# A change to a kernel

A Trainium2 kernel in raw Bass. Each change is traced through the code before it is run; then its result is given, and at the end why.

## The inputs

From the reference program:

~~~python
kernel_name = 'mk_rec_standalone_d1_rec_r8_ae1014'
_drawn_inputs = setup_inputs
def setup_inputs(seed: int=0):
    np.random.seed(seed)
    _w = jnp.asarray
    def _rec_inputs():
        import jax
        import jax.numpy as jnp
        _rk = jax.random.key(seed)
        r_x0 = -0.000520686 + 1.00062 * jax.random.normal(jax.random.fold_in(_rk, 1), (2048, 32, 32), jnp.float32)
        return r_x0
    r_x0 = _rec_inputs()
    def _L0_rec_setup():
        import jax, jax.numpy as jnp
        import numpy as np
        B, M, D = (256, 32, 32)
        H1, H2 = (128, 64)
        def _cin_layer(x0, x, kernel):
            m = x0.shape[1]
            h_prev = x.shape[1]
            W = kernel.reshape(m, h_prev, kernel.shape[1])
            return jnp.einsum('bmd,bhd,mho->bod', x0, x, W)
        key = jax.random.key(seed)
        ks = jax.random.split(key, 5)
        x0 = jax.random.normal(ks[0], (B, M, D), dtype=jnp.float32)
        k1 = jax.random.normal(ks[1], (M * M, M), dtype=jnp.float32) * 0.05
        k2 = jax.random.normal(ks[2], (M * M, H1), dtype=jnp.float32) * 0.05
        k3 = jax.random.normal(ks[3], (M * H1, H2), dtype=jnp.float32) * 0.05
        kf = jax.random.normal(ks[4], (M + H1 + H2, 1), dtype=jnp.float32) * 0.05
        return {'x0': x0, 'k1': k1, 'k2': k2, 'k3': k3, 'kf': kf}
    _L0_rec_all = _L0_rec_setup()
    _L0_rec_in = {k: v for k, v in _L0_rec_all.items() if k in ('k1', 'k2', 'k3', 'kf')}
    del _L0_rec_all
    return {'r_x0': r_x0, 'L0_rec_k1': _L0_rec_in['k1'], 'L0_rec_k2': _L0_rec_in['k2'], 'L0_rec_k3': _L0_rec_in['k3'], 'L0_rec_kf': _L0_rec_in['kf']}
def setup_inputs(seed=0):
    import zlib
    import numpy as np
    out = dict(_drawn_inputs(seed))
    spreads = {}
    factors = {}
    for name, (base, spread) in spreads.items():
        noise = np.random.default_rng([zlib.crc32(name.encode()), seed]).standard_normal(out[name].shape)
        drawn = base * np.exp(spread * noise) if base else spread * noise
        out[name] = jnp.asarray(drawn.astype(out[name].dtype))
    for name, factor in factors.items():
        out[name] = (out[name] * factor).astype(out[name].dtype)
    return out
~~~

## The kernel

This version passes the check below.

~~~python
from contextlib import ExitStack
import numpy as np
import concourse.bass as bass
from concourse import mybir
F32 = mybir.dt.float32
BF16 = mybir.dt.bfloat16
ALU = mybir.AluOpType
ACT = mybir.ActivationFunctionType
AX = mybir.AxisListType
B, M, D = 2048, 32, 32
H1, H2 = 128, 64
G = M
Q = 4
P = Q * M
CHUNK = 512
CHUNKS = 4
SLAB = CHUNKS * CHUNK
SLABS = B * D // SLAB
PAIR = SLAB // 2
BCH = CHUNK // D
WRAP = 2 * M - 1
NBUF = 4
PARTS = 3
K3_PARTS = 2
ZERO, A, B_, C = (0, 0), (9, 2), (6, 6), (7, 8)
UV, UW, VW, WW = range(4)
TILES = 4
FIRST = {UV: (ZERO, A), UW: (ZERO, B_), VW: (A, C), WW: (B_, C)}
SECOND = {UW: (ZERO, C), VW: (A, B_)}
HALFWAY = slice((Q - 1) * M, P)
ORDERS = (FIRST, {t: pair[::-1] for t, pair in FIRST.items()})
FEATS = slice(0, (Q - 1) * M)
KZ, KF2, KF1, PICK, FOLD = (slice(*ends) for ends in (
    (0, 4 * M), (4 * M, 4 * M + 1), (4 * M + 1, 4 * M + 2), (4 * M + 2, 8 * M + 2), (8 * M + 2, 9 * M + 2)))
def index(pair, q, i):
    return tuple((i + first + step * q) % M for first, step in pair)
def rows_of_tables():
    orders = [[index(FIRST[t], q, i) for q in range(Q) for i in range(M)] for t in range(TILES)]
    rows = [[a * M + c for a, c in o] for o in orders] + [[c * M + a for a, c in o] for o in orders]
    return np.array(rows + [[(p % M) * (M + 1) for p in range(P)]])
def selections():
    pick = np.zeros((M, Q, M), np.float32)
    fold = np.zeros((Q, M, M), np.float32)
    home, fix = {}, np.zeros((P, 2, 2, P), np.float32)
    for q in range(Q):
        for i in range(M):
            for m in index((B_, C), q, i):
                pick[m, q, i] += 1
                fold[q, i, m] -= 1
            for n, t in enumerate((UV, WW)):
                home[frozenset(index(FIRST[t], q, i))] = (n, q * M + i)
    for source, t in enumerate((UW, VW)):
        for q in range(Q):
            for i in range(M):
                n, row = home[frozenset(index(SECOND[t], q, i))]
                fix[q * M + i, n, source, row] += (1, 0.5)[n]
    return (np.tile(pick.reshape(M, P), (CHUNKS, 1)),
            fix.reshape(P, 4 * P), fold.reshape(P, M))
def small(kf, pick, fold):
    kz = np.zeros((P, FOLD.stop), np.float32)
    kz[0:H2, M] = kz[H2:, M + 1] = kf[M + H1:, 0]
    kz[:, 2 * M:KZ.stop] = np.tile(np.eye(M, dtype=np.float32), (Q, 2))
    kz[:, KF2] = kf[M:M + H1]
    kz[:, KF1] = np.tile(kf[0:M], (Q, 1))
    kz[:, PICK] = pick
    kz[:, FOLD] = fold
    return kz
def wait(engine, semaphore, value):
    if not isinstance(value, int) or value > 0:
        engine.wait_ge(semaphore, value)
def cin_kernel(nc, u_rows, v_rows, x_chunks, k1g, k2t, k3p, kz, fixes, out):
    with ExitStack() as ctx:
        def sb(name, shape, dt=F32):
            return ctx.enter_context(nc.sbuf_tensor(name, shape, dt))
        def pb(name, shape):
            return ctx.enter_context(nc.psum_tensor(name, shape, F32))
        def sem(name):
            return ctx.enter_context(nc.semaphore(name))
        us = [sb(f"u_{n}", [P, SLAB]) for n in range(NBUF)]
        vs = [sb(f"v_{n}", [P, SLAB]) for n in range(NBUF)]
        xc = [sb(f"xc_{n}", [P, CHUNK]) for n in range(NBUF)]
        split = [sb(f"split_{p}", [P, PARTS, CHUNK], BF16) for p in range(2)]
        low = [sb(f"low_{p}", [P, CHUNK]) for p in range(2)]
        feat = [sb(f"feat_{p}", [P, SLAB]) for p in range(2)]
        prod = [sb(f"prod_{p}", [P, TILES, SLAB]) for p in range(2)]
        xsb = [sb(f"xsb_{p}", [P, CHUNK]) for p in range(2)]
        xy = [sb(f"xy_{p}", [P, CHUNK]) for p in range(2)]
        k3s = us[NBUF - 1][:].rearrange("p (k h) -> p k h", h=H1)
        k2s = vs[NBUF - 1][:, 0:M * G]
        kzs = sb("kzs", [P, FOLD.stop])
        tt = prod[1][:, UW:, :].rearrange("p t n -> p (t n)")[:, 0:(M + WRAP) * 2 * M]
        t_places = tt.rearrange("p (c a) -> p c a", a=2 * M)
        vts = sb("vts", [P, H1])
        idle = sb("idle", [P, CHUNK], BF16)
        vk = sb("vk", [H1, 2 * M])
        k1s = sb("k1s", [P, 2 * TILES + 1, G])
        w = sb("w", [P, TILES, 2 * G])
        wf = sb("wf", [P, G])
        kf1 = kzs[:, KF1]
        picks = sb("picks", [P, P], BF16)
        fixs = sb("fixs", [P, 4 * P])
        ones = sb("ones", [P, CHUNKS])
        sums = sb("sums", [P, SLABS * BCH])
        result = sb("result", [CHUNKS, SLABS * BCH])
        acc = [[pb(f"acc_{p}_{h}", [P, CHUNK]) for h in range(2)] for p in range(2)]
        rot = pb("rot", [P, SLAB])
        vt_ps, v_ps, t_ps = acc[0][1][:, 0:H1], acc[1][1][:, 0:WRAP], acc[0][0]
        sum_ps = acc[1][1][:, P:2 * P].rearrange("p (t g) -> p t g", g=G)
        fixes_ps = acc[1][0][:, P:P + 4 * G].rearrange("p (n g) -> p n g", g=2 * G)
        fold_ps = [acc[1][0][0:M, 2 * G:3 * G], acc[1][1][2 * M:3 * M, 2 * G:3 * G]]
        rest_ps = acc[1][1][2 * M:, 2 * G:3 * G]
        k2_in, kz_in, k3_in = sem("k2_in"), sem("kz_in"), [sem(f"k3_in{n}") for n in range(K3_PARTS)]
        fix_in, k1_in = sem("fix_in"), sem("k1_in")
        first_in = [[sem(f"first_in{s}{half}") for half in range(2)] for s in range(2)]
        uv_in = [sem(f"uv_in{n}") for n in range(NBUF)]
        xc_in = [sem(f"xc_in{n}") for n in range(NBUF)]
        stored = sem("stored")
        idle_ready, ones_ready = sem("idle_ready"), sem("ones_ready")
        tt_cleared, wf_cleared = sem("tt_cleared"), sem("wf_cleared")
        vt_ready, vts_ready, v_done, v_ready = (sem(n) for n in ("vt_ready", "vts_ready", "v_done", "v_ready"))
        t_ready, tt_ready, sum_ready = sem("t_ready"), [sem(f"tt_ready{n}") for n in range(2)], sem("sum_ready")
        w_ready = [sem(f"w_ready{h}") for h in range(2)]
        fix_ready, fixed = sem("fix_ready"), sem("fixed")
        fold_ready = [sem(f"fold_ready{h}") for h in range(2)]
        wf_ready = [sem(f"wf_ready{h}") for h in range(2)]
        picks_ready = sem("picks_ready")
        high_ready, mid_ready = sem("high_ready"), sem("mid_ready")
        low_ready, split_ready = sem("low_ready"), sem("split_ready")
        first_split = sem("first_split")
        rot_ready = sem("rot_ready")
        uv_ready = sem("uv_ready")
        squares_ready = sem("squares_ready")
        products_ready = sem("products_ready")
        feat_ready = sem("feat_ready")
        first_feat = sem("first_feat")
        taken = sem("taken")
        acc_ready = sem("acc_ready")
        x1_ready = sem("x1_ready")
        x1_copied = sem("x1_copied")
        xy_ready = sem("xy_ready")
        sums_ready = sem("sums_ready")
        logits_ready, result_ready = sem("logits_ready"), [sem(f"result_ready{n}") for n in range(2)]
        block = ctx.enter_context(nc.Block())
        def rows_of(x, s, rows, columns, first=0, width=None):
            return bass.AP(tensor=x.tensor, offset=s * (P * columns) + first,
                           ap=[[columns, rows], [1, width or columns]])
        def diagonal(pair, q, turn):
            (c, dc), (a, da) = pair
            at = ((0 if turn else M) + c + dc * q) * 2 * M + a + da * q
            return tt[:, at:at + (M - 1) * (2 * M + 1) + 1:2 * M + 1]
        def place_t(copy, tiles, ready):
            for j in tiles:
                copy(t_places[quad(j), M + j:2 * M:Q, :], t_ps[quad(j), :].rearrange("p (c a) -> p c a", a=2 * M)
                     ).then_inc(ready, 1)
        def await_read(engine, it, n):
            if n % 2:
                engine.wait_ge(taken, 2 * it + (n + 1) // 2)
            else:
                wait(engine, acc_ready, NBUF * it + n)
        def pair(n):
            return slice(n * PAIR, (n + 1) * PAIR)
        def chunk(c):
            return slice(c * CHUNK, (c + 1) * CHUNK)
        def quad(c):
            return slice(c * M, (c + 1) * M)
        K3_COUNT = M // 2 // K3_PARTS
        LOGIT_PARTS = [(0, SLABS - 1), (SLABS - 1, SLABS)]
        @block.sync
        def _(sp):
            def load_xc(s, n):
                sp.dma_start(xc[n][:], rows_of(x_chunks, s, P, CHUNK)).then_inc(xc_in[n], 16)
            def load(s, n):
                sp.dma_start(us[n][:], rows_of(u_rows, s, P, SLAB)).then_inc(uv_in[n], 16)
                sp.dma_start(vs[n][:], rows_of(v_rows, s, P, SLAB)).then_inc(uv_in[n], 16)
            def load_halves(s, half):
                for r, x in ((us, u_rows), (vs, v_rows)):
                    sp.dma_start(r[s][:, pair(half)], rows_of(x, s, P, SLAB, half * PAIR, PAIR)
                                 ).then_inc(first_in[s][half], 16)
            for n in range(K3_PARTS):
                ks = slice(n * K3_COUNT, (n + 1) * K3_COUNT)
                sp.dma_start(k3s[:, ks, :], k3p[:, ks, :]).then_inc(k3_in[n], 16)
            load_xc(0, 0)
            sp.dma_start(k2s, k2t).then_inc(k2_in, 16)
            sp.dma_start(k1s[:], k1g).then_inc(k1_in, 16)
            load_halves(0, 1)
            sp.dma_start(fixs[:], fixes).then_inc(fix_in, 16)
            load_xc(1, 1)
            load_halves(0, 0)
            load_xc(2, 2)
            load_halves(1, 1)
            load_halves(1, 0)
            load_xc(3, 3)
            load(2, 2)
            sp.wait_ge(t_ready, 1)
            load(3, 3)
            def fetch(s, n):
                if isinstance(s, int) and s == NBUF:
                    sp.wait_ge(first_split, 1)
                else:
                    sp.wait_ge(split_ready, s - NBUF)
                load_xc(s, n)
                read = 4 * (s - NBUF + 1)
                sp.wait_ge(uv_ready, read)
                sp.wait_ge(products_ready, read)
                if isinstance(s, int) and s == NBUF:
                    sp.wait_ge(first_feat, 2)
                else:
                    sp.wait_ge(feat_ready, s - NBUF)
                load(s, n)
            for n in range(NBUF):
                fetch(NBUF + n, n)
            with sp.Fori(2, SLABS // NBUF) as it:
                for n in range(NBUF):
                    fetch(NBUF * it + n, n)
            for n, (s0, s1) in enumerate(LOGIT_PARTS):
                sp.wait_ge(result_ready[n], 1)
                sp.dma_start(bass.AP(tensor=out.tensor, offset=s0 * CHUNKS * BCH,
                                     ap=[[BCH, CHUNKS], [CHUNKS * BCH, s1 - s0], [1, BCH]]),
                             result[:, s0 * BCH:s1 * BCH].rearrange("c (s n) -> c s n", n=BCH)).then_inc(stored, 16)
            sp.wait_ge(stored, 32)
        @block.scalar
        def _(act):
            def square_w(s, p, n):
                nc.scalar.activation(prod[p][:, WW, pair(n)], rot[:, pair(n)], ACT.Square).then_inc(squares_ready, 1)
            def square_fields(s, p, n):
                wait(act, acc_ready, s - 1)
                nc.scalar.activation(feat[p][FEATS, :], us[n][FEATS, :], ACT.Square)
            def copy_fields(p, n):
                nc.scalar.copy(feat[p][quad(3), :], us[n][quad(3), :]).then_inc(feat_ready, 1)
            def square_half(half):
                act.wait_ge(first_in[0][half], 32)
                nc.scalar.activation(feat[0][FEATS, pair(half)], us[0][FEATS, pair(half)], ACT.Square)
            def copy_half(half):
                nc.scalar.copy(feat[0][quad(3), pair(half)], us[0][quad(3), pair(half)]).then_inc(first_feat, 1)
            def split_high(s, p, n):
                wait(act, rot_ready, s - 1)
                nc.scalar.activation(split[p][:, 0, :], xc[n][:], ACT.Copy).then_inc(high_ready, 1)
            def split_mid(s, p):
                act.wait_ge(low_ready, s + 1)
                nc.scalar.activation(split[p][:, 1, :], low[p][:], ACT.Copy).then_inc(mid_ready, 1)
            def take_x1(s, p):
                act.wait_ge(x1_ready, s + 1)
                wait(act, xy_ready, s - 1)
                nc.scalar.copy(xsb[p][:], acc[p][0][:]).then_inc(x1_copied, 1)
            act.dma_start(kzs[:], kz).then_inc(kz_in, 16)
            act.wait_ge(xc_in[0], 16)
            split_high(0, 0, 0)
            split_mid(0, 0)
            act.wait_ge(t_ready, 1)
            act.wait_ge(tt_cleared, 1)
            place_t(nc.scalar.copy, range(1, Q), tt_ready[1])
            act.wait_ge(rot_ready, 1)
            square_w(0, 0, 0)
            act.wait_ge(xc_in[1], 16)
            split_high(1, 1, 1)
            act.wait_ge(sum_ready, 1)
            nc.scalar.copy(w[:, :, G:2 * G], sum_ps).then_inc(w_ready[1], 1)
            act.wait_ge(products_ready, 2)
            square_w(0, 0, 1)
            split_mid(1, 1)
            square_half(1)
            copy_half(1)
            act.wait_ge(xc_in[2], 16)
            split_high(2, 0, 2)
            square_half(0)
            act.wait_ge(rot_ready, 2)
            square_w(1, 1, 0)
            split_mid(2, 0)
            copy_half(0)
            act.wait_ge(products_ready, 6)
            square_w(1, 1, 1)
            for half in range(2):
                act.wait_ge(first_in[1][half], 32)
            square_fields(1, 1, 1)
            def step(it, n):
                s = NBUF * it + n
                p, q = n % 2, (n + 1) % 2
                take_x1(s - 1, q)
                if not isinstance(s, int) or s + 1 < SLABS:
                    act.wait_ge(rot_ready, s + 2)
                    await_read(act, it, n)
                    square_w(s + 1, q, 0)
                    m, turn = (n + 1) % NBUF, it + (n + 1) // NBUF
                    wait(act, uv_in[m], 32 * turn + (32 if m > 1 else 0))
                    if not isinstance(s, int) or s < SLABS - 2:
                        after = (n + 2) % NBUF
                        act.wait_ge(xc_in[after], 16 * (it + (n + 2) // NBUF + 1))
                        split_high(s + 2, p, after)
                    if isinstance(s, int) and s == 1:
                        copy_fields(1, 1)
                        split_mid(3, 1)
                    square_fields(s + 1, q, m)
                    if n % 2 == 0:
                        copy_fields(q, m)
                    act.wait_ge(products_ready, 4 * (s + 1) + 2)
                    square_w(s + 1, q, 1)
                    if not isinstance(s, int) or 1 < s < SLABS - 2:
                        split_mid(s + 2, p)
                    if n % 2:
                        copy_fields(q, m)
            for n in range(1, NBUF):
                step(0, n)
            with act.Fori(1, SLABS // NBUF - 1) as it:
                for n in range(NBUF):
                    step(it, n)
            for n in range(NBUF):
                step(SLABS // NBUF - 1, n)
            take_x1(SLABS - 1, (SLABS - 1) % 2)
            s0, s1 = LOGIT_PARTS[0]
            act.wait_ge(logits_ready, 1)
            nc.scalar.copy(result[:, s0 * BCH:s1 * BCH], rot[0:CHUNKS, s0 * BCH:s1 * BCH]).then_inc(result_ready[0], 1)
        @block.gpsimd
        def _(pool):
            def multiply_uv(p, n, half):
                nc.gpsimd.tensor_tensor(prod[p][:, UV, pair(half)], us[n][:, pair(half)], vs[n][:, pair(half)],
                                        ALU.mult).then_inc(uv_ready, 2)
            def split_low(s, p, n):
                pool.wait_ge(high_ready, s + 1)
                nc.gpsimd.tensor_tensor(low[p][:], xc[n][:], split[p][:, 0, :], ALU.subtract).then_inc(low_ready, 1)
            def split_last(s, p):
                pool.wait_ge(mid_ready, s + 1)
                nc.gpsimd.tensor_tensor(split[p][:, 2, :], low[p][:], split[p][:, 1, :], ALU.subtract
                                        ).then_inc(split_ready, 1)
            nc.gpsimd.memset(tt, 0.0).then_inc(tt_cleared, 1)
            pool.wait_ge(k1_in, 16)
            nc.gpsimd.tensor_tensor(w[:, :, 0:G], k1s[:, 0:TILES, :], k1s[:, TILES:2 * TILES, :], ALU.add
                                    ).then_inc(w_ready[0], 1)
            for half in (1, 0):
                pool.wait_ge(first_in[0][half], 32)
                multiply_uv(0, 0, half)
                if half == 1:
                    split_low(1, 1, 1)
                    split_last(1, 1)
            split_low(2, 0, 2)
            def step(it, n):
                s = NBUF * it + n
                if isinstance(s, int) and s + 1 == SLABS:
                    return
                m, turn = (n + 1) % NBUF, it + (n + 1) // NBUF
                wait(pool, uv_in[m], 32 * turn + (32 if m > 1 else 0))
                await_read(pool, it, n)
                for half in (1, 0):
                    if isinstance(s, int) and s == 0:
                        pool.wait_ge(first_in[1][half], 32)
                    multiply_uv((n + 1) % 2, m, half)
                    if isinstance(s, int) and s == 0:
                        if half == 1:
                            split_last(2, 0)
                    elif half == 1 and (not isinstance(s, int) or s < SLABS - 2):
                        split_low(s + 2, n % 2, (n + 2) % NBUF)
                if not isinstance(s, int) or 1 <= s < SLABS - 2:
                    split_last(s + 2, n % 2)
            for n in range(NBUF):
                step(0, n)
            with pool.Fori(1, SLABS // NBUF - 1) as it:
                for n in range(NBUF):
                    step(it, n)
            for n in range(NBUF):
                step(SLABS // NBUF - 1, n)
        @block.vector
        def _(dve):
            nc.vector.memset(idle[:], 0.0).then_inc(idle_ready, 1)
            nc.vector.memset(wf[:], 0.0).then_inc(wf_cleared, 1)
            nc.vector.memset(ones[:], 0.0).then_inc(ones_ready, 1)
            dve.wait_ge(ones_ready, 1)
            for c in range(CHUNKS):
                nc.vector.memset(ones[quad(c), c:c + 1], 1.0).then_inc(ones_ready, 1)
            dve.wait_ge(kz_in, 16)
            nc.vector.tensor_copy(vk[:, WRAP:], kzs[:, KF2]).then_inc(v_ready, 1)
            nc.vector.tensor_copy(picks[:], kzs[:, PICK]).then_inc(picks_ready, 1)
            def split_low(s):
                dve.wait_ge(high_ready, s + 1)
                nc.vector.tensor_tensor(low[s][:], xc[s][:], split[s][:, 0, :], ALU.subtract).then_inc(low_ready, 1)
            def split_last(s):
                dve.wait_ge(mid_ready, s + 1)
                nc.vector.tensor_tensor(split[s][:, 2, :], low[s][:], split[s][:, 1, :], ALU.subtract
                                        ).then_inc(first_split, 1)
            split_low(0)
            dve.wait_ge(vt_ready, 1)
            nc.vector.tensor_copy(vts[:], vt_ps).then_inc(vts_ready, 1)
            dve.wait_ge(v_done, 1)
            nc.vector.tensor_copy(vk[:, 0:WRAP], v_ps).then_inc(v_ready, 1)
            split_last(0)
            def subtract_fixes():
                dve.wait_ge(fix_ready, 2)
                for n, (t, share) in enumerate(((UV, 1.0), (WW, 0.5))):
                    nc.vector.scalar_tensor_tensor(w[:, t, :], w[:, t, :], share, fixes_ps[:, n, :], ALU.mult,
                                                   ALU.subtract).then_inc(fixed, 1)
            def multiply_w(s, p, n, halves=(1, 0)):
                for half in halves:
                    if isinstance(s, int) and s < 2:
                        dve.wait_ge(first_in[s][half], 32)
                    if half == 0:
                        dve.wait_ge(squares_ready, 2 * s + 1)
                    for t, r in ((UW, us), (VW, vs)):
                        nc.vector.tensor_tensor(prod[p][:, t, pair(half)], rot[:, pair(half)], r[n][:, pair(half)],
                                                ALU.mult).then_inc(products_ready, 1)
            def multiply_xy(s, p):
                dve.wait_ge(x1_copied, s + 1)
                dve.wait_ge(acc_ready, s + 1)
                wait(dve, sums_ready, s - 1)
                nc.vector.scalar_tensor_tensor(xy[p][:], acc[p][1][:], kf1, xsb[p][:], ALU.add, ALU.mult
                                               ).then_inc(xy_ready, 1)
                dve.wait_ge(xy_ready, s + 1)
                nc.vector.tensor_reduce(sums[:, bass.ds(s * BCH, BCH)], xy[p][:].rearrange("p (b d) -> p b d", d=D),
                                        AX.X, ALU.add).then_inc(sums_ready, 1)
            dve.wait_ge(t_ready, 1)
            dve.wait_ge(tt_cleared, 1)
            place_t(nc.vector.tensor_copy, range(1), tt_ready[0])
            dve.wait_ge(rot_ready, 1)
            multiply_w(0, 0, 0, (1,))
            subtract_fixes()
            multiply_w(0, 0, 0, (0,))
            dve.wait_ge(wf_cleared, 1)
            dve.wait_ge(fold_ready[0], 1)
            nc.vector.tensor_tensor(wf[quad(0), :], k1s[quad(0), 2 * TILES, :], fold_ps[0], ALU.add
                                    ).then_inc(wf_ready[0], 1)
            dve.wait_ge(fold_ready[1], 1)
            nc.vector.tensor_copy(wf[2 * M:, :], rest_ps).then_inc(wf_ready[1], 1)
            def step(it, n):
                s = NBUF * it + n
                p, q = n % 2, (n + 1) % 2
                if not isinstance(s, int) or s >= 1:
                    multiply_xy(s - 1, q)
                if not isinstance(s, int) or s < SLABS - 1:
                    dve.wait_ge(rot_ready, s + 2)
                    m, turn = (n + 1) % NBUF, it + (n + 1) // NBUF
                    wait(dve, uv_in[m], 32 * turn + (32 if m > 1 else 0))
                    multiply_w(s + 1, q, m)
            for n in range(NBUF):
                step(0, n)
            with dve.Fori(1, SLABS // NBUF - 1) as it:
                for n in range(NBUF):
                    step(it, n)
            for n in range(NBUF):
                step(SLABS // NBUF - 1, n)
            multiply_xy(SLABS - 1, (SLABS - 1) % 2)
            s0, s1 = LOGIT_PARTS[1]
            dve.wait_ge(logits_ready, 2)
            nc.vector.tensor_copy(result[:, s0 * BCH:s1 * BCH], rot[0:CHUNKS, CHUNK:CHUNK + (s1 - s0) * BCH]
                                  ).then_inc(result_ready[1], 1)
        @block.tensor
        def _(pe):
            def rotate(p):
                for part in range(PARTS):
                    for c in range(CHUNKS):
                        mm = nc.tensor.matmul(rot[:, chunk(c)], picks[quad(c), :], split[p][quad(c), part, :],
                                              start=(part == 0), stop=(part == PARTS - 1))
                mm.then_inc(rot_ready, 1)
            def contract(s, h, p, tiles, first):
                for t in tiles:
                    if t == UV:
                        pe.wait_ge(uv_ready, 4 * s + 4)
                    elif t == WW:
                        pe.wait_ge(squares_ready, 2 * s + 2)
                    else:
                        pe.wait_ge(products_ready, 4 * s + (3 if t == UW else 4))
                    for c in range(CHUNKS):
                        mm = nc.tensor.matmul(acc[p][h][quad(c), :], w[:, t, h * G:(h + 1) * G], prod[p][:, t, chunk(c)],
                                              start=(t == first), stop=(first is None and t == tiles[-1]),
                                              skip_group_check=True)
                return mm
            def features(p, opens=False):
                for h, rows in enumerate((slice(0, 2 * M), slice(2 * M, 4 * M))):
                    for c in range(CHUNKS):
                        mm = nc.tensor.matmul(acc[p][h][quad(c), :], wf[rows, :], feat[p][rows, chunk(c)], start=opens,
                                              stop=not opens, skip_group_check=True)
                    if h == 0 and not opens:
                        mm.then_inc(x1_ready, 1)
                if not opens:
                    mm.then_inc(acc_ready, 1)
            def fixes_of_w():
                for n in range(2):
                    for source, t in enumerate((UW, VW)):
                        at = (2 * n + source) * P
                        mm = nc.tensor.matmul(fixes_ps[:, n, :], fixs[:, at:at + P], w[:, t, :],
                                              start=(source == 0), stop=(source == 1))
                    mm.then_inc(fix_ready, 1)
            def tables_of_t():
                for t in range(TILES):
                    parts = [[(order[t], turn) for n, order in enumerate(ORDERS) if (n, t, q) != (1, VW, Q - 1)
                              for turn in range(1 + (order[t][0][0] + order[t][0][1] * q > 0))] for q in range(Q)]
                    for k in range(max(len(of) for of in parts)):
                        for q, of in enumerate(parts):
                            if k < len(of):
                                mm = nc.tensor.matmul(sum_ps[quad(q), t, :], diagonal(of[k][0], q, of[k][1]),
                                                      kzs[:, 2 * M:3 * M], start=(k == 0), stop=(k == len(of) - 1),
                                                      skip_group_check=True)
                mm.then_inc(sum_ready, 1)
            def fold(h):
                pe.wait_ge(fixed, 2)
                mm = nc.tensor.matmul(fold_ps[h], kzs[:, FOLD], w[:, WW, h * G:(h + 1) * G], start=True,
                                      stop=(h == 0), skip_group_check=True)
                if h == 1:
                    nc.tensor.matmul(fold_ps[1], diagonal((ZERO, ZERO), 0, 0), kzs[:, 2 * M:3 * M], start=False,
                                     stop=True, skip_group_check=True)
                    mm = nc.tensor.matmul(rest_ps[M:, :], t_places[:, M:2 * M, WRAP], kzs[:, 2 * M:3 * M], start=True,
                                          stop=True, skip_group_check=True)
                mm.then_inc(fold_ready[h], 1)
            def logits(n):
                s0, s1 = LOGIT_PARTS[n]
                nc.tensor.matmul(rot[0:CHUNKS, n * CHUNK:n * CHUNK + (s1 - s0) * BCH], ones[:],
                                 sums[:, s0 * BCH:s1 * BCH], start=True, stop=True).then_inc(logits_ready, 1)
            def keep_clock_up(bank, count):
                for _ in range(count):
                    nc.tensor.matmul(bank[:], idle[:, 0:P], idle[:], start=True, stop=True)
            pe.wait_ge(idle_ready, 1)
            keep_clock_up(acc[1][0], 10)
            pe.wait_ge(kz_in, 16)
            for n in range(K3_PARTS):
                pe.wait_ge(k3_in[n], 16)
                for j in range(K3_COUNT):
                    k = n * K3_COUNT + j
                    mm = nc.tensor.matmul(vt_ps[quad(k % Q), :], kzs[:, M - 2 * k:2 * M - 2 * k], k3s[:, k, :],
                                          start=(k < Q), stop=(k >= M // 2 - Q), skip_group_check=True)
                if n == 0:
                    keep_clock_up(acc[1][0], 3)
            mm.then_inc(vt_ready, 1)
            keep_clock_up(acc[1][0], 2)
            pe.wait_ge(vts_ready, 1)
            nc.tensor.matmul(v_ps, vts[:], kzs[:, 2 * M:2 * M + WRAP], start=True, stop=True).then_inc(v_done, 1)
            keep_clock_up(acc[1][0], 2)
            pe.wait_ge(v_ready, 2)
            pe.wait_ge(k2_in, 16)
            for c in range(M):
                at = c // Q * 2 * M
                mm = nc.tensor.matmul(t_ps[quad(c % Q), at:at + 2 * M], k2s[:, c * G:(c + 1) * G], vk[:],
                                      start=True, stop=True, skip_group_check=True)
            mm.then_inc(t_ready, 1)
            keep_clock_up(acc[0][1], 2)
            pe.wait_ge(picks_ready, 1)
            pe.wait_ge(first_split, 1)
            rotate(0)
            pe.wait_ge(tt_ready[0], 1)
            pe.wait_ge(tt_ready[1], 3)
            tables_of_t()
            for h in range(2):
                pe.wait_ge(w_ready[h], 1)
            pe.wait_ge(fix_in, 16)
            fixes_of_w()
            fold(0)
            contract(0, 0, 0, (WW,), WW)
            fold(1)
            contract(0, 1, 0, (WW,), WW)
            contract(0, 0, 0, (UW, VW), WW)
            pe.wait_ge(split_ready, 1)
            rotate(1)
            contract(0, 1, 0, (UW, VW), WW)
            contract(0, 0, 0, (UV,), WW)
            contract(0, 1, 0, (UV,), WW).then_inc(taken, 1)
            pe.wait_ge(first_feat, 2)
            for h in range(2):
                pe.wait_ge(wf_ready[h], 1)
            features(0)
            def step(it, n):
                s = NBUF * it + n
                p = n % 2
                if not isinstance(s, int) or s + 1 < SLABS:
                    pe.wait_ge(split_ready, s + 1)
                    pe.wait_ge(products_ready, 4 * s + 4)
                    pe.wait_ge(squares_ready, 2 * s + 2)
                    rotate((n + 1) % 2)
                tiles = (UV, WW, UW, VW)
                wait(pe, xy_ready, s - 1)
                if isinstance(s, int) and s == 1:
                    for h in range(2):
                        contract(1, h, 1, (WW, UW, VW, UV), WW)
                    pe.wait_ge(feat_ready, 1)
                    features(1)
                    return
                if n % 2:
                    contract(s, 0, p, tiles, None).then_inc(x1_ready, 1)
                    contract(s, 1, p, tiles, None).then_inc(acc_ready, 1)
                    return
                contract(s, 0, p, tiles, UV)
                contract(s, 1, p, tiles[:-1], UV)
                pe.wait_ge(xy_ready, s)
                pe.wait_ge(feat_ready, s + 1)
                contract(s, 1, p, tiles[-1:], UV).then_inc(taken, 1)
                features(p)
                features(1 - p, opens=True)
            for n in range(1, NBUF):
                step(0, n)
            with pe.Fori(1, SLABS // NBUF - 1) as it:
                for n in range(NBUF):
                    step(it, n)
            for n in range(NBUF):
                step(SLABS // NBUF - 1, n)
            pe.wait_ge(ones_ready, 1 + CHUNKS)
            pe.wait_ge(sums_ready, SLABS - 1)
            logits(0)
            pe.wait_ge(sums_ready, SLABS)
            logits(1)
def kernel(r_x0, L0_rec_k1, L0_rec_k2, L0_rec_k3, L0_rec_kf):
    import concourse.bacc as bacc
    from concourse.bass_utils import run_bass_kernel_spmd
    x = np.asarray(r_x0).transpose(1, 0, 2).reshape(M, SLABS, SLAB).transpose(1, 0, 2)
    pick, fixes, fold = selections()
    k1g = np.asarray(L0_rec_k1)[rows_of_tables()]
    k1g[TILES + VW, HALFWAY] = 0
    def shifted(shift):
        first, step = shift
        return np.ascontiguousarray(x[:, [(i + first + step * q) % M for q in range(Q) for i in range(M)]])
    arrays = {
        "u_rows": shifted(ZERO),
        "v_rows": shifted(A),
        "x_chunks": np.ascontiguousarray(x.reshape(SLABS, M, CHUNKS, CHUNK).transpose(0, 2, 1, 3)),
        "k1g": np.ascontiguousarray(k1g.transpose(1, 0, 2)),
        "k2t": np.ascontiguousarray(np.asarray(L0_rec_k2).T),
        "k3p": np.ascontiguousarray(np.asarray(L0_rec_k3).reshape(M // 2, 2, H1, H2).transpose(1, 3, 0, 2)
                                    ).reshape(P, M // 2, H1),
        "kz": small(np.asarray(L0_rec_kf), pick, fold),
        "fixes": fixes,
    }
    nc = bacc.Bacc("TRN2", target_bir_lowering=False, num_devices=1)
    ins = [nc.dram_tensor(n, a.shape, mybir.dt.from_np(a.dtype), kind="ExternalInput").ap()
           for n, a in arrays.items()]
    out = nc.dram_tensor("logit", (B, 1), F32, kind="ExternalOutput").ap()
    cin_kernel(nc, *ins, out)
    return run_bass_kernel_spmd(nc, [arrays], core_ids=[0]).results[0]["logit"]
~~~

## The check

Each version is built for the chip and then run in the instruction-level simulator with its race detector on. The run must end, and the outputs must be finite and agree with the reference within bounds. A version can fail by a data race, a semaphore race, a deadlock, NaN or inf, wrong values, a read of memory that it has not written, or a refusal by the build. The simulator fills memory that was never written with NaN and refuses most reads of bytes that still belong to an earlier tile.

## Change 1, to the kernel above

~~~diff
--- before.py
+++ after.py
@@ -27,6 +27,7 @@
 TILES = 4
 FIRST = {UV: (ZERO, A), UW: (ZERO, B_), VW: (A, C), WW: (B_, C)}
 SECOND = {UW: (ZERO, C), VW: (A, B_)}
+LOWER, UPPER = slice(0, 2 * M), slice(2 * M, P)
 HALFWAY = slice((Q - 1) * M, P)
 ORDERS = (FIRST, {t: pair[::-1] for t, pair in FIRST.items()})
 FEATS = slice(0, (Q - 1) * M)
@@ -96,6 +97,7 @@
         k1s = sb("k1s", [P, 2 * TILES + 1, G])
         w = sb("w", [P, TILES, 2 * G])
         wf = sb("wf", [P, G])
+        wy = sb("wy", [2 * M, G])
         kf1 = kzs[:, KF1]
         picks = sb("picks", [P, P], BF16)
         fixs = sb("fixs", [P, 4 * P])
@@ -107,8 +109,8 @@
         vt_ps, v_ps, t_ps = acc[0][1][:, 0:H1], acc[1][1][:, 0:WRAP], acc[0][0]
         sum_ps = acc[1][1][:, P:2 * P].rearrange("p (t g) -> p t g", g=G)
         fixes_ps = acc[1][0][:, P:P + 4 * G].rearrange("p (n g) -> p n g", g=2 * G)
-        fold_ps = [acc[1][0][0:M, 2 * G:3 * G], acc[1][1][2 * M:3 * M, 2 * G:3 * G]]
-        rest_ps = acc[1][1][2 * M:, 2 * G:3 * G]
+        fold_ps = acc[1][0][0:2 * M, 2 * G:3 * G]
+        rest_ps = acc[1][1][:, 2 * G:3 * G]
         k2_in, kz_in, k3_in = sem("k2_in"), sem("kz_in"), [sem(f"k3_in{n}") for n in range(K3_PARTS)]
         fix_in, k1_in = sem("fix_in"), sem("k1_in")
         first_in = [[sem(f"first_in{s}{half}") for half in range(2)] for s in range(2)]
@@ -116,13 +118,13 @@
         xc_in = [sem(f"xc_in{n}") for n in range(NBUF)]
         stored = sem("stored")
         idle_ready, ones_ready = sem("idle_ready"), sem("ones_ready")
-        tt_cleared, wf_cleared = sem("tt_cleared"), sem("wf_cleared")
+        tt_cleared = sem("tt_cleared")
         vt_ready, vts_ready, v_done, v_ready = (sem(n) for n in ("vt_ready", "vts_ready", "v_done", "v_ready"))
         t_ready, tt_ready, sum_ready = sem("t_ready"), [sem(f"tt_ready{n}") for n in range(2)], sem("sum_ready")
         w_ready = [sem(f"w_ready{h}") for h in range(2)]
         fix_ready, fixed = sem("fix_ready"), sem("fixed")
         fold_ready = [sem(f"fold_ready{h}") for h in range(2)]
-        wf_ready = [sem(f"wf_ready{h}") for h in range(2)]
+        wf_ready, wy_ready = [sem(f"wf_ready{h}") for h in range(2)], sem("wy_ready")
         picks_ready = sem("picks_ready")
         high_ready, mid_ready = sem("high_ready"), sem("mid_ready")
         low_ready, split_ready = sem("low_ready"), sem("split_ready")
@@ -133,6 +135,7 @@
         products_ready = sem("products_ready")
         feat_ready = sem("feat_ready")
         first_feat = sem("first_feat")
+        half_opened = sem("half_opened")
         taken = sem("taken")
         acc_ready = sem("acc_ready")
         x1_ready = sem("x1_ready")
@@ -159,6 +162,10 @@
                 wait(engine, acc_ready, NBUF * it + n)
         def pair(n):
             return slice(n * PAIR, (n + 1) * PAIR)
+        def part(half):
+            return slice(half * CHUNK // 2, (half + 1) * CHUNK // 2)
+        def by_chunk(x):
+            return x[:].rearrange("p (c n) -> p c n", n=CHUNK)
         def chunk(c):
             return slice(c * CHUNK, (c + 1) * CHUNK)
         def quad(c):
@@ -227,6 +234,15 @@
                 nc.scalar.activation(feat[p][FEATS, :], us[n][FEATS, :], ACT.Square)
             def copy_fields(p, n):
                 nc.scalar.copy(feat[p][quad(3), :], us[n][quad(3), :]).then_inc(feat_ready, 1)
+            def square_odd_fields(s, p, n):
+                act.wait_ge(acc_ready, s - 1)
+                for half, rows in enumerate((FEATS, quad(0))):
+                    nc.scalar.activation(by_chunk(feat[p])[rows, :, part(half)], by_chunk(us[n])[rows, :, part(half)],
+                                         ACT.Square)
+            def copy_odd_fields(p, n):
+                for half, q in enumerate((3, 1)):
+                    copy = nc.scalar.copy(by_chunk(feat[p])[quad(q), :, part(half)], by_chunk(us[n])[quad(q), :, part(half)])
+                copy.then_inc(feat_ready, 1)
             def square_half(half):
                 act.wait_ge(first_in[0][half], 32)
                 nc.scalar.activation(feat[0][FEATS, pair(half)], us[0][FEATS, pair(half)], ACT.Square)
@@ -289,9 +305,11 @@
                     if isinstance(s, int) and s == 1:
                         copy_fields(1, 1)
                         split_mid(3, 1)
-                    square_fields(s + 1, q, m)
-                    if n % 2 == 0:
-                        copy_fields(q, m)
+                    if n % 2:
+                        square_fields(s + 1, q, m)
+                    else:
+                        square_odd_fields(s + 1, q, m)
+                        copy_odd_fields(q, m)
                     act.wait_ge(products_ready, 4 * (s + 1) + 2)
                     square_w(s + 1, q, 1)
                     if not isinstance(s, int) or 1 < s < SLABS - 2:
@@ -360,7 +378,6 @@
         @block.vector
         def _(dve):
             nc.vector.memset(idle[:], 0.0).then_inc(idle_ready, 1)
-            nc.vector.memset(wf[:], 0.0).then_inc(wf_cleared, 1)
             nc.vector.memset(ones[:], 0.0).then_inc(ones_ready, 1)
             dve.wait_ge(ones_ready, 1)
             for c in range(CHUNKS):
@@ -411,12 +428,12 @@
             multiply_w(0, 0, 0, (1,))
             subtract_fixes()
             multiply_w(0, 0, 0, (0,))
-            dve.wait_ge(wf_cleared, 1)
             dve.wait_ge(fold_ready[0], 1)
-            nc.vector.tensor_tensor(wf[quad(0), :], k1s[quad(0), 2 * TILES, :], fold_ps[0], ALU.add
+            nc.vector.tensor_tensor(wf[0:2 * M, :], k1s[0:2 * M, 2 * TILES, :], fold_ps, ALU.add
                                     ).then_inc(wf_ready[0], 1)
             dve.wait_ge(fold_ready[1], 1)
-            nc.vector.tensor_copy(wf[2 * M:, :], rest_ps).then_inc(wf_ready[1], 1)
+            nc.vector.tensor_copy(wf[2 * M:, :], rest_ps[2 * M:, :]).then_inc(wf_ready[1], 1)
+            nc.vector.tensor_copy(wy[:], rest_ps[0:2 * M, :]).then_inc(wy_ready, 1)
             def step(it, n):
                 s = NBUF * it + n
                 p, q = n % 2, (n + 1) % 2
@@ -460,15 +477,20 @@
                                               start=(t == first), stop=(first is None and t == tiles[-1]),
                                               skip_group_check=True)
                 return mm
-            def features(p, opens=False):
-                for h, rows in enumerate((slice(0, 2 * M), slice(2 * M, 4 * M))):
-                    for c in range(CHUNKS):
-                        mm = nc.tensor.matmul(acc[p][h][quad(c), :], wf[rows, :], feat[p][rows, chunk(c)], start=opens,
-                                              stop=not opens, skip_group_check=True)
-                    if h == 0 and not opens:
-                        mm.then_inc(x1_ready, 1)
-                if not opens:
-                    mm.then_inc(acc_ready, 1)
+            def feature(p, h, weights, rows, opens, closes, columns=slice(0, CHUNK)):
+                for c in range(CHUNKS):
+                    mm = nc.tensor.matmul(acc[p][h][quad(c), columns], weights[rows, :],
+                                          by_chunk(feat[p])[rows, c, columns], start=opens, stop=closes,
+                                          skip_group_check=True)
+                return mm
+            def features(p):
+                feature(p, 0, wf, quad(0), False, True).then_inc(x1_ready, 1)
+                feature(p, 1, wf, UPPER, False, True).then_inc(acc_ready, 1)
+            def features_of_two(p):
+                feature(p, 1, wf, UPPER, False, True)
+                feature(1 - p, 1, wy, LOWER, True, False, part(1)).then_inc(half_opened, 1)
+                feature(p, 0, wf, quad(1), False, True).then_inc(x1_ready, 1)
+                feature(1 - p, 0, wf, quad(0), True, False).then_inc(acc_ready, 1)
             def fixes_of_w():
                 for n in range(2):
                     for source, t in enumerate((UW, VW)):
@@ -489,13 +511,16 @@
                 mm.then_inc(sum_ready, 1)
             def fold(h):
                 pe.wait_ge(fixed, 2)
-                mm = nc.tensor.matmul(fold_ps[h], kzs[:, FOLD], w[:, WW, h * G:(h + 1) * G], start=True,
-                                      stop=(h == 0), skip_group_check=True)
+                for q in (0, 1) if h == 0 else (0, 2):
+                    mm = nc.tensor.matmul((fold_ps if h == 0 else rest_ps)[quad(q), :], kzs[:, FOLD],
+                                          w[:, WW, h * G:(h + 1) * G], start=True, stop=(h == 0), skip_group_check=True)
                 if h == 1:
-                    nc.tensor.matmul(fold_ps[1], diagonal((ZERO, ZERO), 0, 0), kzs[:, 2 * M:3 * M], start=False,
-                                     stop=True, skip_group_check=True)
-                    mm = nc.tensor.matmul(rest_ps[M:, :], t_places[:, M:2 * M, WRAP], kzs[:, 2 * M:3 * M], start=True,
-                                          stop=True, skip_group_check=True)
+                    for q in (0, 2):
+                        nc.tensor.matmul(rest_ps[quad(q), :], diagonal((ZERO, ZERO), 0, 0), kzs[:, 2 * M:3 * M],
+                                         start=False, stop=True, skip_group_check=True)
+                    for q in (1, 3):
+                        mm = nc.tensor.matmul(rest_ps[quad(q), :], t_places[:, M:2 * M, WRAP], kzs[:, 2 * M:3 * M],
+                                              start=True, stop=True, skip_group_check=True)
                 mm.then_inc(fold_ready[h], 1)
             def logits(n):
                 s0, s1 = LOGIT_PARTS[n]
@@ -551,6 +576,7 @@
             pe.wait_ge(first_feat, 2)
             for h in range(2):
                 pe.wait_ge(wf_ready[h], 1)
+            pe.wait_ge(wy_ready, 1)
             features(0)
             def step(it, n):
                 s = NBUF * it + n
@@ -559,7 +585,13 @@
                     pe.wait_ge(split_ready, s + 1)
                     pe.wait_ge(products_ready, 4 * s + 4)
                     pe.wait_ge(squares_ready, 2 * s + 2)
+                    if n % 2 and (not isinstance(s, int) or s > 1):
+                        pe.wait_ge(half_opened, 2 * it + n // 2)
                     rotate((n + 1) % 2)
+                if n % 2 and (not isinstance(s, int) or s > 1):
+                    if isinstance(s, int) and s + 1 == SLABS:
+                        pe.wait_ge(half_opened, SLABS // 2 - 1)
+                    feature(p, 1, wf, UPPER, False, False, part(0))
                 tiles = (UV, WW, UW, VW)
                 wait(pe, xy_ready, s - 1)
                 if isinstance(s, int) and s == 1:
@@ -577,8 +609,7 @@
                 pe.wait_ge(xy_ready, s)
                 pe.wait_ge(feat_ready, s + 1)
                 contract(s, 1, p, tiles[-1:], UV).then_inc(taken, 1)
-                features(p)
-                features(1 - p, opens=True)
+                features_of_two(p)
             for n in range(1, NBUF):
                 step(0, n)
             with pe.Fori(1, SLABS // NBUF - 1) as it:
~~~

### Trace

1. Hunks in order.
 - `LOWER`, `UPPER`: row slices 0:64 and 64:128.
 - `wy`: new SBUF tensor [64, 32] fp32.
 - `fold_ps` becomes `acc[1][0][0:64, 64:96]`; `rest_ps` becomes all 128 partitions of `acc[1][1][:, 64:96]`.
 - Semaphores: `wf_cleared` goes, `wy_ready` and `half_opened` arrive.
 - Helpers `part(half)` and `by_chunk(x)`.
 - ACT: `square_odd_fields` and `copy_odd_fields`, used when n is even (odd slab s+1, `feat[1]`).
 - DVE: memset of `wf` removed; `wf[0:64]` from `k1s` plus `fold_ps`; `wf[64:]` and `wy` from `rest_ps`.
 - PE: `features` split into `feature`, `features`, `features_of_two`; `fold` writes more quadrants; a `wy_ready` wait; in odd steps a `half_opened` wait and an early `UPPER`/`part(0)` matmul.

2. Names and space. `rotate` uses `for part in range(PARTS)`, which is local to `rotate`; `step` and the ACT helpers see the outer function. `for q in (0, 1) if h == 0 else (0, 2)` parses as a conditional tuple. `wy` adds 128 bytes per partition, and two semaphores replace one. No problem.

3. Weights. Is every row of `wf` written without the memset? `wf[0:2 * M, :]` and `wf[2 * M:, :]` cover all 128 rows. Row table 8 uses `p % M`, so `k1s` quads 0 and 1 are equal. `fold(0)` writes quads 0 and 1 of `fold_ps` with the same product, hence `wf` quads 0 and 1 are equal. `k1s` reaches DVE through `k1_in` -> `w_ready[0]` -> PE -> `fold_ready[0]`. No wait on `wf_cleared` remains. Closed.

4. `fold(1)`. Quads 0 and 2 get the start matmul, then the diagonal with start=False; quads 1 and 3 get the linear table with start=True. Could the later starts clear quads 0 and 2? The Trainium skill's PSUM page puts the cleared region at bank × written quadrants, so they are untouched, and those sums are complete anyway. `wf[64:96]` and `wy[0:32]` hold the square weights, `wf[96:128]` and `wy[32:64]` the linear ones.

5. PSUM overlap in setup. `fixes_ps` is columns 128:384 of `acc[1][0]` and is consumed before `fixed` reaches 2, on which `fold` waits. In `acc[1][1]`, `v_ps` (0:63) and `sum_ps` (128:256) were read before `v_done`'s successors and `w_ready[1]`. After `fold_ready[0]` PE writes `acc[0][0]`, `acc[1][1]`, `acc[0][1]` and `rot`; DVE reads `acc[1][0]`. After `fold_ready[1]` DVE reads `acc[1][1]` twice, and PE next writes that bank in step 1, after both `wf_ready` and `pe.wait_ge(wy_ready, 1)`. Neither read shares a bank with a live write.

6. `tt` aliases `prod[1]`. Its new readers in `fold(1)` are issued before `rotate(1)`. Writers of `prod[1]` UW, VW and WW wait for `rot_ready` 2, and PE matmuls complete in order. Closed.

7. Feature data. Odd slab: columns 0:256 of each chunk have squares in quads 0, 1, 2 and fields in quad 3; columns 256:512 have squares in quad 0 and fields in quad 1. Is stale data used? Quads 2 and 3 of the second half are stale (finite since slab 1). The reads are `wy, LOWER, part(1)`: quad 0 squares and quad 1 fields, matching `wy`; `wf, UPPER, part(0)`: quad 2 squares and quad 3 fields, matching `wf`; and `wf, quad(0)` over all columns: squares. None touches stale bytes. Even slab uses quad 1 for h=0 and `UPPER` for h=1 of a fully filled `feat[0]`. Slab 1 uses `square_fields`/`copy_fields` and `features(1)`, also full.

8. Accumulation bits for `acc[1][1]`. In even step s, `feature(1 - p, 1, wy, LOWER, True, False, part(1))` starts on columns 256:512 only. What becomes of columns 0:256, which hold slab s-1's old sums? The start clears the bits of the whole 2 KiB bank in each written quadrant; c = 0..3 cover all four. The next `UPPER`, `part(0)` matmul with start=False finds clear bits and overwrites, setting them. `contract(s, 1, p, tiles, None)` then adds on all 512 columns. No second start intervenes. `acc[1][0]` is opened on full width. Values stay right.

9. Row tiles in one bank. `LOWER` (rows 0:64) and `UPPER` (rows 64:128) both write `acc[1][1]`; different row tiles must not run together there. SLABS = 32. Even steps 2, 4, ..., 30 each increment `half_opened` once, on the last of the four matmuls. s=3: wait 1, one given. s=5 (it=1, n=1): wait 2, from s=2 and 4. s=7: 3. s=29 (it=7, n=1): 14. s=31 skips the rotate branch and waits `SLABS // 2 - 1` = 15, from s=30. Each value needs exactly the preceding increment, and only PE increments, so neither hang nor ambiguity.

10. Other neighbours. In `features_of_two` the order is `acc[0][1]` UPPER, `acc[1][1]` LOWER, `acc[0][0]` quad 1, `acc[1][0]` quad 0: four different banks. The `rotate` that follows writes `rot` only. The next write to `acc[1][0]` is a K=128 contraction using all rows. In `features`, quad 0 and UPPER go to separate banks. Closed.

11. Readers of accumulators. Opening slab s+1 in `acc[1]` comes after `pe.wait_ge(xy_ready, s)`, so slab s-1 has been read. The early odd matmul precedes `wait(pe, xy_ready, s - 1)`, but the even step already waited for that same value. `x1_ready` sits on the last closer of `acc[0][0]`; `acc_ready` comes after the closer of `acc[0][1]`. While ACT reads `acc[0][0]` PE writes `acc[1][0]`, `rot` or `acc[1][1]`. Good.

12. `feat[1]` reuse. Slab s odd waits `acc_ready >= s-1`, meaning slabs 0..s-2 are complete; slab s-2's last feature read precedes its `contract(s,1)` increment. For slab 3 the value is 2. `feat[0]` reads for an even slab all precede its `acc_ready`. `feat_ready` still gains one per slab from slab 1 on: the even step waits s+1, which covers `feat[1]` for both the opening and the next step's `part(0)` read. SP's reload of `us` waits on the final copy's increment, and ACT is strict FIFO. Could the cycle close into a deadlock? ACT for slab s+1 needs `acc_ready` s, given by odd slab s-1, independent of slab s+1. Closed.

13. Legality. The fold add has one PSUM input and one SBUF input, both from partition 0. K=32 and K=64 tiles start at 0, 32 or 64; outputs of 32 partitions start on quadrants; 256 or 512 fp32 columns stay in one bank.

14. No fault found. The riskiest access is the start=False write to columns 0:256 of `acc[1][1]`: its values close on the bank-wide clear by the `part(1)` start, its ordering on `pe.wait_ge(half_opened, 2 * it + n // 2)`. The remaining doubt is whether the simulator clears bits bank-wide as the chip does. The forecast is a pass.

Verdict before the run: it passes the check (chance of passing: 88 in 100).

### Result

The version passed the check. It also gave the right result on a Trainium2 chip.

## Why change 1 passed

A near version failed with a data race:

~~~text
PsumBankConflict: PSUM bank conflict (core 0): PE WRITE(acc_1_1) and the earlier PE WRITE(acc_1_1) both use PSUM bank 3, partitions 0-31, and nothing orders them: the earlier instruction is PE instruction #299 and engine PE is only synchronized with PE instructions through #262. PSUM collision: two Tensor Engine matmuls from different row tiles (stationary operands at SBUF partitions 0 and 64, tiling mode 64x32) write the same PSUM bank quadrant (partitions 0-31 and 0-31) without ordering. The PE array runs different row tiles of one tiling mode concurrently; on trn2 this is NRT error 1004 (PSUM_COLLISION) at 4 or more fp32 columns per matmul and silently wrong sums at 1-2 columns.
[cut]
~~~

From that version to this one:

~~~diff
--- before.py
+++ after.py
@@ -136,4 +136,5 @@
         feat_ready = sem("feat_ready")
         first_feat = sem("first_feat")
+        half_opened = sem("half_opened")
         taken = sem("taken")
         acc_ready = sem("acc_ready")
@@ -477,19 +478,18 @@
                                               skip_group_check=True)
                 return mm
-            def feature(p, h, weights, rows, opens, columns=slice(0, CHUNK)):
+            def feature(p, h, weights, rows, opens, closes, columns=slice(0, CHUNK)):
                 for c in range(CHUNKS):
                     mm = nc.tensor.matmul(acc[p][h][quad(c), columns], weights[rows, :],
-                                          by_chunk(feat[p])[rows, c, columns], start=opens, stop=not opens,
+                                          by_chunk(feat[p])[rows, c, columns], start=opens, stop=closes,
                                           skip_group_check=True)
                 return mm
             def features(p):
-                feature(p, 0, wf, quad(0), False).then_inc(x1_ready, 1)
-                feature(p, 1, wf, UPPER, False).then_inc(acc_ready, 1)
+                feature(p, 0, wf, quad(0), False, True).then_inc(x1_ready, 1)
+                feature(p, 1, wf, UPPER, False, True).then_inc(acc_ready, 1)
             def features_of_two(p):
-                feature(p, 1, wf, UPPER, False)
-                feature(1 - p, 1, wy, LOWER, True, part(1))
-                feature(p, 0, wf, quad(1), False).then_inc(x1_ready, 1)
-                feature(1 - p, 0, wf, quad(0), True).then_inc(acc_ready, 1)
-                feature(1 - p, 1, wf, UPPER, True, part(0))
+                feature(p, 1, wf, UPPER, False, True)
+                feature(1 - p, 1, wy, LOWER, True, False, part(1)).then_inc(half_opened, 1)
+                feature(p, 0, wf, quad(1), False, True).then_inc(x1_ready, 1)
+                feature(1 - p, 0, wf, quad(0), True, False).then_inc(acc_ready, 1)
             def fixes_of_w():
                 for n in range(2):
@@ -586,5 +586,11 @@
                     pe.wait_ge(products_ready, 4 * s + 4)
                     pe.wait_ge(squares_ready, 2 * s + 2)
+                    if n % 2 and (not isinstance(s, int) or s > 1):
+                        pe.wait_ge(half_opened, 2 * it + n // 2)
                     rotate((n + 1) % 2)
+                if n % 2 and (not isinstance(s, int) or s > 1):
+                    if isinstance(s, int) and s + 1 == SLABS:
+                        pe.wait_ge(half_opened, SLABS // 2 - 1)
+                    feature(p, 1, wf, UPPER, False, False, part(0))
                 tiles = (UV, WW, UW, VW)
                 wait(pe, xy_ready, s - 1)
~~~

The weakest point is the two K=64 writes to `acc[1][1]` when an odd slab opens. `feature(1 - p, 1, wy, LOWER, True, False, part(1))` uses the row tile at partition 0, and `feature(p, 1, wf, UPPER, False, False, part(0))` the one at partition 64. The message and the PSUM page both say that different row tiles may not write one bank quadrant unordered. The two writes here use disjoint columns, and the near version was refused all the same.

The near version issued both in `features_of_two` with only bank-`acc[1][0]` and bank-`acc[0][0]` matmuls and no wait between them. Its message names `acc_1_1`, partitions 0 and 64, mode 64x32, and PE synchronized only through #262 when the earlier write was #299. Here the UPPER write moves to the odd step behind `pe.wait_ge(half_opened, 2 * it + n // 2)`, or behind the wait for `SLABS // 2 - 1` in the last slab. The increment sits on the LOWER group's last matmul, and matmuls complete in program order.

The flag matters too. By the PSUM page a start clears the whole bank's bits in the written quadrants. The LOWER start therefore lets the part(0) write overwrite old sums. The near version's second start on part(0) would likely have cleared part(1)'s bits, so its partial sums would be lost at the next `contract` (not run separately). `opens=False` avoids that.

The trace in hindsight. The forecast was right. Steps 8 and 9 decided it; the counts 1, 2, 3, 14 and 15 recount correctly.

Step 5, "`fixes_ps` is columns 128:384 of `acc[1][0]`", is false: `P:P + 4 * G` is columns 128:256. The conclusion stands, since `fold_ps` is columns 64:96 and `fold` waits for `fixed` in any case.

Step 7, "Even slab uses quad 1 for h=0", is false for slab 0: `features(0)` uses `quad(0)`, whose weights and squares are the same as those of quad 1.

Step 11, "While ACT reads `acc[0][0]` PE writes `acc[1][0]`, `rot` or `acc[1][1]`", is false for slab 0: `features(0)` signals `x1_ready` and then writes `acc[0][1]`, still another bank.

Step 12, "precedes its `contract(s,1)` increment", is false for slab 1: `features(1)` gives that increment, and the value 2 for slab 3 still holds.

The result settles the doubt of step 14 for this kernel: the simulator and the chip both gave right values with the part(0) write at start=False.

To carry over. When a full-height matmul is split into row tiles of one tiling mode that write one PSUM bank quadrant, check for a wait or an explicit drain between the tiles even at disjoint columns, and check that only the first of them starts the accumulation.
